# A change to a kernel

A Trainium2 kernel in raw Bass for eight cores. Each change is traced through the code before it is run; then its result is given, and at the end why.

## The inputs

From the reference program:

~~~python
kernel_name = 'mk_seq_postln_d1_jaxref_r8_e93d8a'
~~~

The reference program's inputs, by name, type and shape, before any split over the cores:

~~~text
L0_attn_x: float32 [2, 2048, 128]
L0_attn_W_in: float32 [128, 512]
L0_attn_conv_w: float32 [256, 1, 4]
L0_attn_conv_b: float32 [256]
L0_attn_W_x: float32 [256, 33]
L0_attn_A_log: float32 [256, 16]
L0_attn_D_param: float32 [256]
L0_attn_dt_bias: float32 [256]
L0_attn_W_out: float32 [256, 128]
L0_ffn_w_gate: float32 [352, 128]
L0_ffn_w_up: float32 [352, 128]
L0_ffn_w_down: float32 [128, 352]
~~~

## The kernel

This version passes the check below. Parts that the changes do not touch are left out, as marked.

~~~python
from contextlib import ExitStack
import concourse.bass as bass
from concourse import mybir
F32 = mybir.dt.float32
BF16 = mybir.dt.bfloat16
ALU = mybir.AluOpType
ACT = mybir.ActivationFunctionType
AX_X = mybir.AxisListType.X
P = 128
DM = 128
NH = 2
DI = NH * P
NS = 16
NTAP = 4
HALO = NTAP - 1
FI = 352
FJ = -(-FI // P)
FP = FJ * P
QB = 16
WCOLS = 2 * FP + FI
EPS = 1e-5
LOGIT_MAX = 40.0
MAGIC = float(2 ** 22)
LEAST = 1.5 * MAGIC
SHRINK = 1.0 - 2.0 ** -22
N_CORES = 8
T = 512
N_PRE_T = 3 * T
LEN = (T, 2 * T, T)
N_PRE = len(LEN) - 1
SEG = N_PRE
OFF = tuple(sum(LEN[:c]) for c in range(N_PRE + 1))
PIECES = tuple(n // T for n in LEN)
ALL_T = sum(LEN)
TT = T // P
GROUPS = tuple((t, t + 1) for t in range(TT))
Q_FIRST = tuple(lo * FI // QB for lo, _ in GROUPS)
VEC_STATES = ((0, 3, 8, 12), (1, 3, 8, 11, 14))
AT_TAPS = 0
AT_SEG_TAPS = 0
AT_Z = 4
AT_R = (4, 6)
AT_BC = (6, 7)
AT_LESS = (9, 9)
AT_LESS2 = (9, 11)
AT_SILU = (8, 7)
AT_DT = (11, 10)
AT_HIGH = (11, 9)
AT_MID = (12, 12)
AT_THIRD = (15, 13)
AT_CLAMP = (6, 7)
AT_SOFTPLUS = (7, 9)
AT_LAG = 10
AT_U = (11, 11)
AT_ZERO = 8
AT_TURN = 14
AT_KEEP = 1
FFN_ORDER = (0, 1, 2, 0, 0, 3, 1, 1, 2, 2, 0, 0, 3, 0, 0, 3, 1, 1, 0, 1, 0, 1, 0, 2, 3, 2, 1, 2,
             1, 2, 1, 3, 3, 2, 3, 2, 2, 0, 3, 0, 3, 0, 3, 0, 1, 0, 1, 1, 1, 2, 1, 2, 0, 2, 3, 0,
             3, 0, 3, 2, 1, 2, 1, 3, 1, 3, 2, 2, 3, 2, 3, 3, 0, 1, 0, 1, 2, 2, 3, 3, 3)
N_WEIGHT = 8
N_WIDE = N_WEIGHT // 2
N_BROW = 2
N_CROW = 3
N_PROD = 3
N_H = 3
V_PROD = ((NS - 2, 1), (NS - 1, 0), (NS - 1, 1))
N_SPLIT = 3
ROWS = N_SPLIT * 2 * NS
LOOK = 2
LAG = 2
C_LATE = 1
WARM_UP = 9
WARM_HEAD = 20
WARM_X = (16, 0, 0, 0)
WARM_H = (4, 2, 2, 0)
QSTEPS = 8
Q_ABS = 5
PACK = {}
for _name, _width in (("conv_b", NH), ("dt_bias", NH), ("D", NH), ("valid", N_PRE_T // T), ("A_log", NH * NS),
                      ("W_x", NH * (2 * NS + 1)), ("eye", P), ("pick", 2 * NS)):
    PACK[_name] = (sum(w for _, w in PACK.values()), _width)
PACK_COLS = sum(w for _, w in PACK.values())
def is_vec(c, s):
    return s in VEC_STATES[c]
def drives(c, s, half=NH - 1):
    done = sum(t < s + (half == NH - 1) for t in VEC_STATES[c]) * PIECES[c]
    return sum(len(VEC_STATES[b]) * PIECES[b] for b in range(c)) + done + (half < NH - 1)
def weighed(c, s, half=NH - 1):
    done = sum(t not in VEC_STATES[c] for t in range(s + (half == NH - 1))) * PIECES[c]
    return sum((NS - len(VEC_STATES[b])) * PIECES[b] for b in range(c)) + done + (half < NH - 1)
def sums(c, s, half=NH - 1):
    return NH * (c * NS + s) + half + 1
def last_vec(c, s):
    return max(((b, t) for b in range(N_PRE) for t in VEC_STATES[b] if (b, t) < (c, s)), default=None)
def mamba_ffn_program(nc, x_pre, x_seg, x_rows, pack, taps, w_in_d, w_out_d, w_ffn, out):
    ctx = ExitStack()
    with ctx:
        def sb(name, shape, dt=F32):
            return ctx.enter_context(nc.sbuf_tensor(name, shape, dt))
        def bank(name):
            return ctx.enter_context(nc.psum_tensor(name, [P, T], F32))
        def sem(name):
            return ctx.enter_context(nc.semaphore(name))
        packed = sb("packed", [P, PACK_COLS])
        def param(name, *shape):
            at, width = PACK[name]
            t = packed[:, at:at + width]
            return t.rearrange("p (h n) -> p h n", h=NH) if shape else t
        conv_bias, dt_b, d_skip, valid, ident, pick = (param(n) for n in ("conv_b", "dt_bias", "D", "valid", "eye", "pick"))
        a_log, w_x = param("A_log", NH), param("W_x", NH)
# ... lines 112 to 115 left out
        a_neg = sb("a_neg", [P, NH, NS])
# ... lines 117 to 126 left out
        xc = sb("xc", [P, NH, ALL_T])
        silu_z = sb("silu_z", [P, NH, T])
        pick_row = sb("pick_row", [ROWS, 2 * NS], BF16)
        neg_eye = sb("neg_eye", [(N_SPLIT - 1) * 2 * NS, 2 * NS], BF16)
        bc_rest = sb("bc_rest", [4 * NS, T])
        bc_parts = sb("bc_parts", [ROWS, ALL_T], BF16)
        dt = sb("dt", [P, NH, ALL_T])
        u = sb("u", [P, NH, ALL_T])
        lag = sb("lag", [P, NH, 1 + N_PRE_T])
        weight = sb("weight", [P, N_WEIGHT, NH * T])
        acc = sb("acc", [P, N_PRE, NH, NS])
        h0 = sb("h0", [P, NH, NS])
        y_gated = sb("y_gated", [P, NH, T])
        x_res = sb("x_res", [P, TT, DM])
        stats = sb("stats", [P, 2, TT, 6])
        mean_var = sb("mean_var", [P, 2, TT, 2])
        rstd = sb("rstd", [P, 2, TT])
        shift = sb("shift", [P, 2, TT])
        x1 = sb("x1", [P, TT, DM])
        x1_q = sb("x1_q", [P, TT, DM])
        x1_qt = sb("x1_qt", [P, T])
        gate = sb("gate", [P, TT, FI])
        hid = sb("hid", [P, TT, FI])
        w_raw = gate[:, :, :].rearrange("p t f -> p (t f)")[:, 0:WCOLS]
        w_quant = hid[:, :, :].rearrange("p t f -> p (t f)")[:, 0:3 * FP]
# ... lines 152 to 157 left out
        q_m = sb("q_m", [P, TT * FI])
        def tokens(c, piece=None):
            if piece is None:
                return slice(OFF[c], OFF[c] + LEN[c])
            return slice(OFF[c] + piece * T, OFF[c] + (piece + 1) * T)
        def h_at(s, halves):
            return lag[:, halves, s % N_H * T:(s % N_H + 1) * T]
        def prod_at(s, halves):
            return dt[:, halves, s % N_PROD * T:(s % N_PROD + 1) * T]
        def c_row_at(s):
            return xc[:, 0, s % N_CROW * T:(s % N_CROW + 1) * T]
        def weight_at(c, s, half):
            if PIECES[c] == 2:
                return weight[:, s % N_WIDE * 2 + half]
            return weight[:, s % N_WEIGHT, half * T:(half + 1) * T]
        kd_banks = ctx.enter_context(nc.psum_tensor("kd_banks", [P, 4, T], F32))
        row_banks = ctx.enter_context(nc.psum_tensor("row_banks", [P, 4, T], F32))
        def wide(banks, first):
            return banks[:, first:first + 2].rearrange("p b t -> p (b t)")
        d_banks = kd_banks[:, 2:4]
        d_bank = [kd_banks[:, 2 + half] for half in range(NH)]
# ... lines 179 to 186 left out
        def piece_of(bank, piece):
            return bank[:, piece * T:(piece + 1) * T]
        def row_bank(c, s):
            return wide(row_banks, (s + 1) % N_BROW * 2) if PIECES[c] == 2 else b_bank[s % N_BROW]
        seg_b_bank, seg_c_bank = b_bank[2:4], b_bank[0:2]
        y_bank = k_bank
        tile_first, tile_second = (*d_bank, *seg_c_bank), (*seg_b_bank, *k_bank)
        first_banks, second_banks = ([banks[lo:hi] for lo, hi in GROUPS] for banks in (tile_first, tile_second))
        def tile_at(banks, g, first=0):
            n = GROUPS[g][1] - GROUPS[g][0]
            return banks[:, first * n * P:(first + 1) * n * P]
# ... lines 198 to 236 left out
        dt_ready = sem("dt_ready")
        lag_ready = sem("lag_ready")
        u_ready = sem("u_ready")
        b_rep = sem("b_rep")
        drive_done = sem("drive_done")
        w_ready = sem("w_ready")
        z_weighted = sem("z_weighted")
        acc_done = sem("acc_done")
        h0_step = sem("h0_step")
        sb_rep = sem("sb_rep")
        sc_rep = sem("sc_rep")
        sdrive_ready = sem("sdrive_ready")
        c_ready = sem("c_ready")
        h_ready = sem("h_ready")
        prod_ready = sem("prod_ready")
        v_prod_ready = sem("v_prod_ready")
        summed = sem("summed")
        y_ready = sem("y_ready")
        out_done = [sem(f"out_done{p}") for p in range(len(GROUPS))]
        bn = [[sem(f"bn{i}_{p}") for p in range(len(GROUPS))] for i in range(2)]
        mv = [[sem(f"mv{i}_{p}") for p in range(len(GROUPS))] for i in range(2)]
        var = [[sem(f"var{i}_{p}") for p in range(len(GROUPS))] for i in range(2)]
        shift_ready = [[sem(f"shift_ready{i}_{p}") for p in range(len(GROUPS))] for i in range(2)]
        rstd_ready = [[sem(f"rstd_ready{i}_{p}") for p in range(len(GROUPS))] for i in range(2)]
        normed = [[sem(f"normed{i}_{p}") for p in range(len(GROUPS))] for i in range(2)]
        qx = [sem(f"qx{p}") for p in range(len(GROUPS))]
        qx_turned = [sem(f"qx_turned{p}") for p in range(len(GROUPS))]
        qxt = [sem(f"qxt{p}") for p in range(len(GROUPS))]
        gate_done = [sem(f"gate_done{t}") for t in range(TT)]
        gate_ready = [sem(f"gate_ready{t}") for t in range(TT)]
# ... lines 267 to 276 left out
        def _(sp):
            first = T + HALO
            for half in range(NH):
                at = slice(half * P, (half + 1) * P)
                sp.dma_start(w_in[:, at], w_in_d[:, at]).then_inc(conv_loaded[half], 16)
                sp.dma_start(taps_bc[:, at, :], taps[:, at, :].broadcast_to([P, P, NTAP])).then_inc(conv_loaded[half], 16)
                if half == 0:
                    sp.dma_start(pre_t[:, 0:first], x_pre[:, 0:first]).then_inc(first_loaded, 16)
                    sp.dma_start(packed[:, :], pack).then_inc(loaded, 16)
            sp.dma_start(w_raw[:, :], w_ffn).then_inc(ffn_loaded, 16)
            sp.dma_start(w_out[:, :, :], w_out_d).then_inc(ffn_loaded, 16)
            sp.dma_start(pre_t[:, first:], x_pre[:, first:]).then_inc(x_loaded, 16)
            sp.dma_start(seg_t[:, :], x_seg).then_inc(x_loaded, 16)
            sp.dma_start(w_in[:, DI:], w_in_d[:, DI:]).then_inc(x_loaded, 16)
            sp.dma_start(x_res[:, :, :], x_rows.rearrange("(t p) d -> p t d", p=P)).then_inc(res_loaded, 16)
            for (lo, hi), last_norm in zip(GROUPS, normed[1]):
                sp.wait_ge(last_norm, hi - lo)
                sp.dma_start(out[lo * P:hi * P, :].rearrange("(t p) d -> p t d", p=P),
                             out_rows[:, lo:hi]).then_inc(stored, 16)
            sp.wait_ge(stored, 16 * len(GROUPS))
        @block.tensor
        def _(pe):
# ... lines 299 to 321 left out
            def z(half):
                pe.wait_ge(acc_done, sums(*last_vec(1, AT_Z + 1)))
                mm(d_bank[half], w_in[:, DI + half * P:DI + (half + 1) * P], seg_t[:, HALO:HALO + T],
                   start=True, stop=True).then_inc(z_done, 1)
            def r(c, piece):
                if c == 0:
                    pe.wait_ge(loaded, 16)
                pe.wait_ge(xc_ready, (c + 1) * NH)
                for half in range(NH):
                    last = mm(piece_of(r_bank[c], piece), w_x[:, half, 2 * NS:2 * NS + 1].broadcast_to([P, P]),
                              xc[:, half, tokens(c, piece)], start=half == 0, stop=half == NH - 1)
                last.then_inc(r_done, 1)
            def bc(c, piece):
                if c == 0:
                    pe.wait_ge(w_valid_ready, 1)
                for half in range(NH):
                    by = w_x[:, half, 0:2 * NS] if c == SEG else w_valid[:, OFF[c] // T + piece, half]
                    last = mm(piece_of(bc_bank[c], piece)[0:2 * NS], by, xc[:, half, tokens(c, piece)],
                              start=half == 0, stop=half == NH - 1)
                last.then_inc(bc_done, 1)
            def less(c, part):
                if c == 1 and part == 1:
                    pe.wait_ge(neg_ready, 1)
                pe.wait_ge(bc_part, (c - 1) * (N_SPLIT - 1) + part + 1)
                taken = slice((part - 1) * 2 * NS, part * 2 * NS)
                for piece in range(PIECES[c]):
                    last = mm(piece_of(bc_bank[c], piece)[0:2 * NS], neg_eye[taken, :], bc_parts[taken, tokens(c, piece)],
                              start=False, stop=True, skip_group_check=True)
                last.then_inc(rest_done, 1)
            def row_read(c, s):
                if is_vec(c, s):
                    pe.wait_ge(drive_done, drives(c, s))
                else:
                    pe.wait_ge(acc_done, sums(c, s))
            def stay_warm(bank, products):
                last = None
                for _ in range(products):
                    last = mm(bank, zeros[:, 0:P], zeros[:, 0:bank.shape[-1]], start=True, stop=True)
                return last
            def zero_r():
                pe.wait_ge(dt_ready, 2 * NH)
                for piece in range(PIECES[1]):
                    last = stay_warm(piece_of(zero_bank[1], piece), 1)
                last.then_inc(d_zeroed, 1)
            def row(c, s):
                if s == 0:
                    pe.wait_ge(bc_ready, c + 1)
# ... lines 369 to 381 left out
            def turn_weights(n):
                pe.wait_ge(wq, QSTEPS)
                if n == 0:
                    pe.wait_ge(dt_ready, (SEG + 1) * NH)
                if n == 1:
                    pe.wait_ge(bc_ready, SEG + 1)
                if n == 2:
                    pe.wait_ge(w_kept, 1)
                for j in range(FJ):
                    last = turn(k_bank[n % 2][:, j * P:(j + 1) * P],
                                w_quant[:, (n * FJ + j) * P:(n * FJ + j + 1) * P], ident)
                last.then_inc(w_turned, 1)
# ... lines 394 to 420 left out
            for s in range(NS):
                if s + N_BROW < NS:
                    row(1, s + N_BROW)
                if s == AT_SEG_TAPS: conv(SEG, 0, 0, range(0, 2))
                if s == AT_SEG_TAPS + 1: conv(SEG, 0, 0, range(2, 4))
                if s == AT_SEG_TAPS + 2: conv(SEG, 1, 0, range(0, 2))
                if s == AT_SEG_TAPS + 3: conv(SEG, 1, 0, range(2, 4))
                if s == AT_Z:
                    z(0)
                    z(1)
                if s == AT_R[1]: r(SEG, 0)
                if s == AT_BC[1]: bc(SEG, 0)
                if s == AT_LESS[1]: less(SEG, 1)
                if s == AT_LESS2[1]: less(SEG, 2)
                if s == AT_TURN:
                    for part in range(3):
                        turn_weights(part)
            def seg_rows(s):
                for banks, first, at, read, reads, done in ((seg_b_bank, 0, s, sdrive_ready, NH, sb_rep),
                                                            (seg_c_bank, 2, NS + s, c_ready, 1, sc_rep)):
                    if s < 2:
                        row_read(N_PRE - 1, NS - N_BROW + first // 2)
                    else:
                        pe.wait_ge(read, (s - 1) * reads)
                    mm(banks[s % 2][:, :], pick_row[:, at:at + 1].broadcast_to([ROWS, P]), bc_parts[:, tokens(SEG)],
                       start=True, stop=True).then_inc(done, 1)
            def skip():
                pe.wait_ge(w_kept, 3)
                pe.wait_ge(skip_ready, 1)
                for half in range(NH):
                    mm(y_bank[half][:, :], skip_diag[:, half], xc[:, half, tokens(SEG)], start=True, stop=False)
            def add(s, half):
                if (s, half) in V_PROD:
                    pe.wait_ge(v_prod_ready, V_PROD.index((s, half)) + 1)
                else:
                    pe.wait_ge(prod_ready, s + 1)
                mm(y_bank[half][:, :], ident, prod_at(s, half), start=False,
                   stop=s == NS - 1).then_inc(summed, 1)
            def out_proj(g):
                pe.wait_ge(y_ready, g + 1)
                pe.wait_ge(h_ready, NH * NS)
                pe.wait_ge(c_ready, NS)
                mm(out_at[g], ident, x_res[:, g], start=True, stop=False)
                for half in range(NH):
                    last = mm(out_at[g], y_gated[:, half, g * P:(g + 1) * P], w_out[:, half], start=False,
                              stop=half == NH - 1)
                last.then_inc(out_done[g], 1)
            def turn_qx(g):
                lo, hi = GROUPS[g]
                pe.wait_ge(qx[g], QSTEPS)
                for t in range(lo, hi):
                    last = turn(turn_x_at[g][:, (t - lo) * P:(t - lo + 1) * P], x1_q[:, t], ident)
                last.then_inc(qx_turned[g], 1)
            def gate_proj(g):
                lo, hi = GROUPS[g]
                pe.wait_ge(qxt[g], 1)
                for t in range(lo, hi):
                    mm(gate_at[g][t - lo], x1_qt[:, t * P:(t + 1) * P], gate_t[:, 0:FI],
                       start=True, stop=True).then_inc(gate_done[t], 1)
            def up_proj(g):
                lo, hi = GROUPS[g]
                pe.wait_ge(sdrive_ready, NH * NS)
                pe.wait_ge(y_ready, len(GROUPS))
                for t in range(lo, hi):
                    mm(up_at[g][t - lo], x1_qt[:, t * P:(t + 1) * P], up_t[:, 0:FI],
                       start=True, stop=True).then_inc(up_done[t], 1)
            def add_x1(g):
                pe.wait_ge(hid_ready[g], 1)
                mm(down_at[g], ident, x1[:, g], start=True, stop=False)
            def turn_qh(g):
                pe.wait_ge(qh[g], QSTEPS)
                for j in range(FJ):
                    last = turn(turn_h_at[g][:, j * P:(j + 1) * P], hid_q[:, g, j * P:(j + 1) * P], ident)
                last.then_inc(qh_turned[g], 1)
            def down(g):
                pe.wait_ge(qht[g], 1)
                for j in range(FJ):
                    last = mm(down_at[g], hid_qt[:, j, g * P:(g + 1) * P], down_t[:, j], start=False, stop=j == FJ - 1)
                last.then_inc(down_done[g], 1)
            pe.wait_ge(bc_ready, SEG + 1)
            for s in range(LOOK):
                seg_rows(s)
# ... lines 503 to 514 left out
            for g in range(len(GROUPS)):
                out_proj(g)
            pe.wait_ge(y_ready, len(GROUPS))
            stay_warm(second_banks[-1][-1][:, :], WARM_X[0])
            turn_qx(0)
# ... lines 520 to 542 left out
        def _(act):
            fn = nc.scalar.activation
            def exp_tables():
                nc.scalar.preload_act_table_set("natural_log_exp_and_others")
            exp_tables()
            act.wait_ge(loaded, 16)
            fn(a_neg[:, :, :], a_log, ACT.Exp).then_inc(a_done, 1)
            act.wait_ge(a_done, 1)
            nc.scalar.mul(a_neg[:, :, :], a_neg[:, :, :], -1.0).then_inc(a_done, 1)
            def silu_x(c, half):
                act.wait_ge(conv_done[half], c + 1)
                fn(xc[:, half, tokens(c)], conv_bank[c][half], ACT.Silu, bias=conv_bias[:, half:half + 1]).then_inc(xc_ready, 1)
            def silu_of_z(half):
                act.wait_ge(z_done, half + 1)
                fn(silu_z[:, half], d_bank[half], ACT.Silu).then_inc(z_ready, 1)
            def take_bc(c, part):
                if part == 0:
                    act.wait_ge(bc_done, sum(PIECES[0:c + 1]))
                else:
                    act.wait_ge(rest_done, (c - 1) * (N_SPLIT - 1) + part)
                nc.scalar.copy(bc_parts[part * 2 * NS:(part + 1) * 2 * NS, tokens(c)],
                               bc_bank[c][0:2 * NS]).then_inc(bc_part if part < N_SPLIT - 1 else bc_ready, 1)
            def log_exp(c):
                e = [dt[:, half, tokens(c)] for half in range(NH)]
                for half in range(NH):
                    act.wait_ge(v_ready, c * NH + half + 1)
                    fn(e[half], e[half], ACT.Exp).then_inc(sp_exp, 1)
                for half in range(NH):
                    act.wait_ge(sp_exp, c * NH + half + 1)
                    fn(e[half], e[half], ACT.Ln, bias=1.0).then_inc(sp_ln, 1)
            def weights(c, s):
                if c == 0 and s >= N_WEIGHT:
                    act.wait_ge(acc_done, sums(0, s - N_WEIGHT))
                if c == 1 and s < N_WIDE:
                    act.wait_ge(acc_done, sums(0, NS - N_WEIGHT + 2 * s + 1))
                if c == 1 and s >= N_WIDE:
                    act.wait_ge(acc_done, sums(1, s - N_WIDE))
                for half in range(NH):
                    if s == 0:
                        act.wait_ge(lag_ready, c * NH + half + 1)
                    fn(weight_at(c, s, half), lag[:, half, tokens(c)], ACT.Exp,
                       scale=a_neg[:, half, s:s + 1]).then_inc(w_ready, 1)
            def keep_weights(n):
                act.wait_ge(w_turned, n + 1)
                to = (gate_t[:, :], up_t[:, :], down_t[:, :, :].rearrange("p j d -> p (j d)"))[n]
                nc.scalar.copy(to, k_bank[n % 2][:, 0:FP]).then_inc(w_kept, 1)
            silu_x(0, 0)
            act.wait_ge(wq, Q_ABS - 1)
            fn(q_m[:, 0:WCOLS], q_n[:, 0:WCOLS], ACT.Abs, scale=MAGIC).then_inc(wq, 1)
            silu_x(0, 1)
            nc.scalar.copy(pick_row[:, :], pick[0:ROWS, :]).then_inc(pick_ready, 1)
            exp_tables()
            log_exp(0)
            act.wait_ge(bc_high, 1)
            nc.scalar.copy(bc_parts[2 * NS:4 * NS, tokens(0)], bc_rest[2 * NS:4 * NS, 0:LEN[0]]).then_inc(bc_mid, 1)
            act.wait_ge(a_done, 2)
            for c in range(N_PRE):
                for s in range(NS):
# ... lines 601 to 610 left out
                        log_exp(n)
                    if s == AT_HIGH[c]: take_bc(n, 0)
                    if s == AT_MID[c]: take_bc(n, 1)
                    if s == AT_THIRD[c]: take_bc(n, 2)
            def seg_step(s):
                if s == 0:
                    act.wait_ge(dt_ready, (SEG + 1) * NH)
                if s < N_WEIGHT:
                    act.wait_ge(acc_done, sums(N_PRE - 1, NS - N_WIDE + s // 2))
                else:
                    act.wait_ge(h_ready, NH * (s - N_WEIGHT + 1))
                for half in range(NH):
                    fn(weight_at(SEG, s, half), dt[:, half, tokens(SEG)], ACT.Exp,
                       scale=a_neg[:, half, s:s + 1]).then_inc(w_ready, 1)
            def take_c(s):
                act.wait_ge(sc_rep, s + 1)
                if s >= N_CROW:
                    act.wait_ge(prod_ready, s - N_CROW + 1)
                nc.scalar.copy(c_row_at(s), seg_c_bank[s % 2][:, :]).then_inc(c_ready, 1)
            def norm_apply(g, which):
                act.wait_ge(rstd_ready[which][g], 1)
                act.wait_ge(shift_ready[which][g], 1)
                rows, to = ((out_at, x1), (down_at, out_rows))[which]
                fn(to[:, g], rows[g], ACT.Identity, bias=shift[:, which, g:g + 1],
                   scale=rstd[:, which, g:g + 1]).then_inc(normed[which][g], 1)
            def magnitude(q, n, to):
                act.wait_ge(q, Q_ABS - 1)
                fn(to, n, ACT.Abs, scale=MAGIC).then_inc(q, 1)
            def abs_x(g):
                at = slice(Q_FIRST[g] * QB, Q_FIRST[g] * QB + DM)
                magnitude(qx[g], q_n[:, at], q_m[:, at])
            def abs_h(g):
                at = slice(Q_FIRST[g] * QB, Q_FIRST[g] * QB + FI)
                magnitude(qh[g], q_n[:, at], q_m[:, at])
            def keep_qx(g):
                act.wait_ge(qx_turned[g], 1)
                nc.scalar.copy(x1_qt[:, g * P:(g + 1) * P], turn_x_at[g]).then_inc(qxt[g], 1)
            def silu_gate(g):
                act.wait_ge(gate_done[g], 1)
                fn(gate[:, g], gate_at[g][0], ACT.Silu).then_inc(gate_ready[g], 1)
            def keep_qh(g):
                act.wait_ge(qh_turned[g], 1)
                nc.scalar.copy(hid_qt[:, :, g * P:(g + 1) * P],
                               turn_h_at[g].rearrange("p (j t) -> p j t", t=P)).then_inc(qht[g], 1)
            for s in range(NS):
                seg_step(s)
                if s == AT_KEEP:
                    for part in range(3):
                        keep_weights(part)
                if s >= C_LATE:
                    take_c(s - C_LATE)
            nc.scalar.preload_act_table_set("silu_and_others")
            for s in range(NS - C_LATE, NS):
                take_c(s)
            norm_apply(0, 0)
            norm_apply(1, 0)
            abs_x(0)
            norm_apply(2, 0)
            norm_apply(3, 0)
            abs_x(1)
            keep_qx(0)
            abs_x(2)
            silu_gate(0)
            keep_qx(1)
            abs_x(3)
            silu_gate(1)
# ... lines 677 to 690 left out
            norm_apply(2, 1)
        def quantise(engine, ops, step, q, src, tiles, width, dst, first=0):
            blocks = tiles * width // QB
            n_, m_ = (t[:, first * QB:(first + blocks) * QB] for t in (q_n, q_m))
            scale, inv = (t[:, first:first + blocks] for t in (q_scale, q_inv))
            def spread(t):
                return t.unsqueeze(2).broadcast_to([P, blocks, QB])
            def by_block(t):
                return t.rearrange("p (b k) -> p b k", k=QB)
            if step > 1:
                engine.wait_ge(q, step - 1)
            if step == 1:
                ops.tensor_reduce(scale, by_block(src), AX_X, ALU.max, apply_absolute_value=True).then_inc(q, 1)
            if step == 2:
                ops.tensor_scalar(scale, scale, 1.0 / 6.0, 1e-12, ALU.mult, ALU.max).then_inc(q, 1)
            if step == 3:
                ops.reciprocal(inv, scale).then_inc(q, 1)
            if step == 4:
                ops.scalar_tensor_tensor(by_block(n_), by_block(src), SHRINK, spread(inv), ALU.mult,
                                         ALU.mult).then_inc(q, 1)
            if step == 6:
                ops.scalar_tensor_tensor(n_, m_, LEAST, n_, ALU.max, ALU.subtract).then_inc(q, 1)
            if step == 7:
                ops.scalar_tensor_tensor(n_, m_, LEAST, n_, ALU.max, ALU.subtract).then_inc(q, 1)
            if step == 8:
                ops.tensor_tensor(dst, n_.rearrange("p (t b k) -> p t b k", t=tiles, k=QB),
                                spread(scale).rearrange("p (t b) k -> p t b k", t=tiles), ALU.mult).then_inc(q, 1)
        def quantise_hid(engine, ops, g, step):
            lo, hi = GROUPS[g]
            if step == 1:
                for t in range(lo, hi):
                    engine.wait_ge(hid_ready[t], 1)
            quantise(engine, ops, step, qh[g], hid[:, lo:hi].rearrange("p t f -> p (t f)"), hi - lo, FI,
                     hid_q[:, lo:hi, 0:FI].rearrange("p t (b k) -> p t b k", k=QB), Q_FIRST[g])
        @block.vector
        def _(vec):
            V = nc.vector
            def quantise_weights(step):
                if step == 1:
                    vec.wait_ge(ffn_loaded, 16 * n_ffn_loads)
                quantise(vec, V, step, wq, w_raw, 1, WCOLS, w_quant[:, 0:WCOLS].rearrange("p (t b k) -> p t b k", t=1, k=QB))
            def quantise_x1(g, step):
                lo, hi = GROUPS[g]
                if step == 1:
                    vec.wait_ge(normed[0][g], hi - lo)
                quantise(vec, V, step, qx[g], x1[:, lo:hi].rearrange("p t d -> p (t d)"), hi - lo, DM,
                         x1_q[:, lo:hi].rearrange("p t (b k) -> p t b k", k=QB), Q_FIRST[g])
            def clamp(c):
                vec.wait_ge(r_done, sum(PIECES[0:c + 1]))
                for half in range(NH):
                    V.tensor_scalar(dt[:, half, tokens(c)], r_bank[c], dt_b[:, half:half + 1], LOGIT_MAX,
                                    ALU.add, ALU.min).then_inc(v_ready, 1)
            def softplus(c):
                for half in range(NH):
                    vec.wait_ge(sp_ln, c * NH + half + 1)
                    V.scalar_tensor_tensor(dt[:, half, tokens(c)], r_bank[c], dt_b[:, half:half + 1],
                                           dt[:, half, tokens(c)], ALU.add, ALU.max).then_inc(dt_ready, 1)
            def run_lag(c):
                if c == 0:
                    vec.wait_ge(lag0_ready, 1)
                vec.wait_ge(d_zeroed, c + 1)
                for half in range(NH):
                    vec.wait_ge(dt_ready, c * NH + half + 1)
                    if c > 0:
                        vec.wait_ge(lag_ready, (c - 1) * NH + half + 1)
                    V.tensor_tensor_scan(lag[:, half, 1 + OFF[c]:1 + OFF[c] + LEN[c]], zero_bank[c],
                                         dt[:, half, tokens(c)], lag[:, half, OFF[c]:OFF[c] + 1],
                                         ALU.max, ALU.add).then_inc(lag_ready, 1)
            def drive_step(c, s, half):
                if half == 0:
                    vec.wait_ge(b_rep, c * NS + s + 1)
                    vec.wait_ge(u_ready, c + 1)
                    if (c, s) == (0, VEC_STATES[0][0]):
                        vec.wait_ge(lag_ready, NH)
# ... lines 765 to 770 left out
                if PIECES[c] == 1:
                    row = row_bank(c, s).unsqueeze(1).broadcast_to([P, NH, T])
                    V.tensor_tensor(drive_banks[c], u[:, :, tokens(c)], row, ALU.mult).then_inc(drive_done, 1)
                else:
                    if half == 1:
                        vec.wait_ge(acc_done, sums(c, s, 0))
                    V.tensor_tensor(drive_wide, u[:, half, tokens(c)], row_bank(c, s),
                                    ALU.mult).then_inc(drive_done, 1)
            def sum_half(c, s, half):
                if is_vec(c, s):
                    vec.wait_ge(w_ready, sums(c, s, half))
                    vec.wait_ge(drive_done, drives(c, s, half if PIECES[c] == 2 else NH - 1))
                    by = drive_wide if PIECES[c] == 2 else drive_banks[c][:, half]
                else:
                    vec.wait_ge(b_rep, c * NS + s + 1)
                    vec.wait_ge(z_weighted, weighed(c, s, half if PIECES[c] == 2 else NH - 1))
                    by = row_bank(c, s)
                w = weight_at(c, s, half)
                V.scalar_tensor_tensor(w, w, 1.0, by, ALU.mult, ALU.mult,
                                       accum_out=acc[:, c, half, s:s + 1]).then_inc(acc_done, 1)
            def first_state():
                vec.wait_ge(acc_done, NH * NS * N_PRE)
                V.tensor_tensor(h0[:, :, :], acc[:, 0], acc[:, 1], ALU.add).then_inc(h0_step, 1)
            def seg_drive_step(s, half):
                if s == 0 and half == 0:
                    vec.wait_ge(u_ready, SEG + 1)
                    vec.wait_ge(acc_done, sums(*last_vec(SEG, 0)))
                vec.wait_ge(sb_rep, s + 1)
                if s > 0:
                    vec.wait_ge(h_ready, NH * (s - 1) + half + 1)
                V.tensor_tensor(d_bank[half], u[:, half, tokens(SEG)], seg_b_bank[s % 2],
                                ALU.mult).then_inc(sdrive_ready, 1)
            def scan_step(s, half):
                if s == 0 and half == 0:
                    vec.wait_ge(h0_step, 1)
                if half == 0 and s >= N_H:
                    vec.wait_ge(prod_ready, s - N_H + 1)
                vec.wait_ge(w_ready, sums(SEG, s, half))
                vec.wait_ge(sdrive_ready, NH * s + half + 1)
                V.tensor_tensor_scan(h_at(s, half), weight_at(SEG, s, half), d_bank[half],
                                     h0[:, half, s:s + 1], ALU.mult, ALU.add).then_inc(h_ready, 1)
            def weigh_h(s, half):
                vec.wait_ge(c_ready, s + 1)
                vec.wait_ge(h_ready, NH * s + half + 1)
                vec.wait_ge(summed, NH * (s - N_PROD + 1))
                V.tensor_tensor(prod_at(s, half), h_at(s, half), c_row_at(s), ALU.mult).then_inc(v_prod_ready, 1)
            def gate_y(g):
                vec.wait_ge(summed, NH * NS)
                vec.wait_ge(z_ready, NH)
                at = slice(GROUPS[g][0] * P, GROUPS[g][1] * P)
                for half in range(NH):
                    last = V.tensor_tensor(y_gated[:, half, at], y_bank[half][:, at], silu_z[:, half, at], ALU.mult)
                last.then_inc(y_ready, 1)
            def norm_stats(g, which):
                vec.wait_ge((out_done, down_done)[which][g], 1)
                V.bn_stats(stats[:, which, g], (out_at, down_at)[which][g]).then_inc(bn[which][g], 1)
            def norm_aggregate(g, which):
                vec.wait_ge(bn[which][g], 1)
                for t in range(*GROUPS[g]):
                    last = V.bn_aggr(mean_var[:, which, t], stats[:, which, t])
                last.then_inc(mv[which][g], 1)
            def norm_apply_last(g):
                vec.wait_ge(rstd_ready[1][g], 1)
                V.tensor_scalar(out_rows[:, g], down_at[g], mean_var[:, 1, g, 0:1], rstd[:, 1, g:g + 1],
                                ALU.subtract, ALU.mult).then_inc(normed[1][g], 1)
            def hidden(g, t):
                vec.wait_ge(up_done[t], 1)
                vec.wait_ge(gate_ready[t], 1)
                V.tensor_tensor(hid[:, t], gate[:, t], up_at[g][t - GROUPS[g][0]], ALU.mult).then_inc(hid_ready[t], 1)
            def ffn_step(g, step):
                if step == 0: gate_y(g)
                if step == 1: norm_stats(g, 0)
                if step == 2: norm_aggregate(g, 0)
                if 3 <= step < 7: quantise_x1(g, step - 2)
                if 7 <= step < 10: quantise_x1(g, step - 1)
                if step == 10: hidden(g, g)
                if 11 <= step < 15: quantise_hid(vec, V, g, step - 10)
                if 15 <= step < 18: quantise_hid(vec, V, g, step - 9)
                if step == 18: norm_stats(g, 1)
                if step == 19: norm_aggregate(g, 1)
                if step == 20: norm_apply_last(g)
# ... lines 852 to 861 left out
            last.then_inc(skip_ready, 1)
            V.tensor_scalar(neg_eye[:, :], pick[0:(N_SPLIT - 1) * 2 * NS, :], -1.0, None, ALU.mult).then_inc(neg_ready, 1)
            for n in range(N_PRE_T // T):
                last = V.tensor_scalar(w_valid[:, n], w_x[:, :, 0:2 * NS], valid[:, n:n + 1], None, ALU.mult)
# ... lines 866 to 890 left out
            for s in range(NS):
                sum_half(1, s, 0)
                if is_vec(1, s):
                    drive_step(1, s, 1)
                elif s + 1 < NS and is_vec(1, s + 1):
                    drive_step(1, s + 1, 0)
                sum_half(1, s, 1)
                if s == AT_CLAMP[1]: clamp(SEG)
                if s == AT_SOFTPLUS[1]: softplus(SEG)
            for half in range(NH):
                seg_drive_step(0, half)
            first_state()
            for s in range(NS):
                for half in range(NH):
                    scan_step(s, half)
                if s + 1 < NS:
                    for half in range(NH):
                        seg_drive_step(s + 1, half)
            for s, half in V_PROD:
                weigh_h(s, half)
            reached = [0] * len(GROUPS)
            for g in FFN_ORDER:
                ffn_step(g, reached[g])
                reached[g] += 1
        @block.gpsimd
        def _(pool):
            G = nc.gpsimd
            G.memset(zeros[:, :], 0.0).then_inc(zeros_ready, 1)
# ... lines 919 to 922 left out
            def dt_times_x(c):
                pool.wait_ge(dt_ready, (c + 1) * NH)
                pool.wait_ge(xc_ready, (c + 1) * NH)
                to, step, x = (t[:, :, tokens(c)] for t in (u, dt, xc))
                G.tensor_tensor(to, step, x, ALU.mult).then_inc(u_ready, 1)
            def weigh_u(c, s):
                pool.wait_ge(u_ready, c + 1)
                if PIECES[c] == 1:
                    pool.wait_ge(w_ready, sums(c, s))
                    w = weight[:, s % N_WEIGHT].rearrange("p (h t) -> p h t", h=NH)
                    G.tensor_tensor(w, w, u[:, :, tokens(c)], ALU.mult).then_inc(z_weighted, 1)
                    return
                for half in range(NH):
                    pool.wait_ge(w_ready, sums(c, s, half))
                    w = weight_at(c, s, half)
                    G.tensor_tensor(w, w, u[:, half, tokens(c)], ALU.mult).then_inc(z_weighted, 1)
            def weigh_h(s):
                pool.wait_ge(c_ready, s + 1)
                pool.wait_ge(h_ready, NH * (s + 1))
                if s >= N_PROD:
                    pool.wait_ge(summed, NH * (s - N_PROD + 1))
                halves = [half for half in range(NH) if (s, half) not in V_PROD]
                if halves:
                    at = slice(halves[0], halves[-1] + 1)
                    row = c_row_at(s).unsqueeze(1).broadcast_to([P, len(halves), T])
                    G.tensor_tensor(prod_at(s, at), h_at(s, at), row, ALU.mult).then_inc(prod_ready, 1)
            def inverse_deviation(g, which):
                lo, hi = GROUPS[g]
                pool.wait_ge(mv[which][g], 1)
                to = rstd[:, which, lo:hi]
                G.tensor_tensor(to, mean_var[:, which, lo:hi, 1], eps[:, lo:hi], ALU.add).then_inc(var[which][g], 1)
                pool.wait_ge(var[which][g], 1)
                G.tensor_tensor(to, to, minus_half[:, lo:hi], ALU.pow).then_inc(rstd_ready[which][g], 1)
                if (g, which) != (len(GROUPS) - 1, 1):
                    pool.wait_ge(rstd_ready[which][g], 1)
                    G.tensor_scalar(shift[:, which, lo:hi], mean_var[:, which, lo:hi, 0], rstd[:, which, lo:hi], -1.0,
                                    ALU.mult, ALU.mult).then_inc(shift_ready[which][g], 1)
            pool.wait_ge(fills, 4)
            dt_times_x(0)
            for c in range(N_PRE):
                for s in range(NS):
                    if not is_vec(c, s):
                        weigh_u(c, s)
                    if s == AT_U[c]: dt_times_x(c + 1)
            for s in range(NS):
                weigh_h(s)
            for g in range(len(GROUPS)):
                inverse_deviation(g, 0)
            for g in range(len(GROUPS)):
                inverse_deviation(g, 1)
def kernel(**inputs):
    import numpy as np
    from concourse import bacc
    from concourse.bass_utils import run_bass_kernel_spmd
    arrays = {n.removeprefix("L0_"): np.asarray(a) for n, a in inputs.items()}
    x = arrays["attn_x"]
    n_seq, seq_len, _ = x.shape
    quarters = seq_len // T
    assert seq_len == N_PRE_T + T and n_seq * quarters == N_CORES
    def by_channel(a):
        return a.reshape(NH, P, -1).transpose(1, 0, 2).reshape(P, -1)
# ... lines 984 to 996 left out
    pick[0:N_SPLIT * 2 * NS] = np.tile(np.eye(2 * NS, dtype=np.float32), (N_SPLIT, 1))
# ... lines 998 to 1015 left out
    args = [nc.dram_tensor("in_" + n, in_maps[0][n].shape, F32, kind="ExternalInput").ap() for n in order]
    out = nc.dram_tensor("out", (T, DM), F32, kind="ExternalOutput").ap()
# ... lines 1018 to 1022 left out
~~~

## The check

Each version is built for the chip and then run in the instruction-level simulator with its race detector on. The run must end, and the outputs must be finite and agree with the reference within bounds. A version can fail by a data race, a semaphore race, a deadlock, NaN or inf, wrong values, a read of memory that it has not written, or a refusal by the build. The simulator fills memory that was never written with NaN and refuses most reads of bytes that still belong to an earlier tile.

## Change 1, to the kernel above

~~~diff
--- before.py
+++ after.py
@@ -54,7 +54,6 @@
 AT_U = (11, 11)
 AT_ZERO = 8
 AT_TURN = 14
-AT_KEEP = 1
 FFN_ORDER = (0, 1, 2, 0, 0, 3, 1, 1, 2, 2, 0, 0, 3, 0, 0, 3, 1, 1, 0, 1, 0, 1, 0, 2, 3, 2, 1, 2,
              1, 2, 1, 3, 3, 2, 3, 2, 2, 0, 3, 0, 3, 0, 3, 0, 1, 0, 1, 1, 1, 2, 1, 2, 0, 2, 3, 0,
              3, 0, 3, 2, 1, 2, 1, 3, 1, 3, 2, 2, 3, 2, 3, 3, 0, 1, 0, 1, 2, 2, 3, 3, 3)
@@ -64,12 +63,14 @@
 N_CROW = 3
 N_PROD = 3
 N_H = 3
-V_PROD = ((NS - 2, 1), (NS - 1, 0), (NS - 1, 1))
+V_PROD = ((NS - 1, 1),)
+POOL_DRIVES = (2, 5, 8, 11, 13)
+DRIVE_EARLY = 2
+B_EARLY = 2
 N_SPLIT = 3
 ROWS = N_SPLIT * 2 * NS
 LOOK = 2
 LAG = 2
-C_LATE = 1
 WARM_UP = 9
 WARM_HEAD = 20
 WARM_X = (16, 0, 0, 0)
@@ -91,6 +92,10 @@
     return sum((NS - len(VEC_STATES[b])) * PIECES[b] for b in range(c)) + done + (half < NH - 1)
 def sums(c, s, half=NH - 1):
     return NH * (c * NS + s) + half + 1
+def seg_drives(s, half=NH - 1):
+    return NH * sum(t not in POOL_DRIVES for t in range(s)) + (half + 1) * (s not in POOL_DRIVES)
+def pool_drives(s):
+    return sum(t <= s for t in POOL_DRIVES)
 def last_vec(c, s):
     return max(((b, t) for b in range(N_PRE) for t in VEC_STATES[b] if (b, t) < (c, s)), default=None)
 def mamba_ffn_program(nc, x_pre, x_seg, x_rows, pack, taps, w_in_d, w_out_d, w_ffn, out):
@@ -136,6 +141,8 @@
         weight = sb("weight", [P, N_WEIGHT, NH * T])
         acc = sb("acc", [P, N_PRE, NH, NS])
         h0 = sb("h0", [P, NH, NS])
+        b_row = sb("b_row", [P, 2, T])
+        pool_drive = sb("pool_drive", [P, 2, NH, T])
         y_gated = sb("y_gated", [P, NH, T])
         x_res = sb("x_res", [P, TT, DM])
         stats = sb("stats", [P, 2, TT, 6])
@@ -246,6 +253,8 @@
         sb_rep = sem("sb_rep")
         sc_rep = sem("sc_rep")
         sdrive_ready = sem("sdrive_ready")
+        b_row_ready = sem("b_row_ready")
+        pdrive_ready = sem("pdrive_ready")
         c_ready = sem("c_ready")
         h_ready = sem("h_ready")
         prod_ready = sem("prod_ready")
@@ -436,13 +445,16 @@
                     for part in range(3):
                         turn_weights(part)
             def seg_rows(s):
-                for banks, first, at, read, reads, done in ((seg_b_bank, 0, s, sdrive_ready, NH, sb_rep),
-                                                            (seg_c_bank, 2, NS + s, c_ready, 1, sc_rep)):
+                for banks, first, at, done in ((seg_b_bank, 0, s, sb_rep), (seg_c_bank, 2, NS + s, sc_rep)):
                     if s < 2:
                         row_read(N_PRE - 1, NS - N_BROW + first // 2)
+                    elif first == 2:
+                        pe.wait_ge(c_ready, s - 1)
+                    elif s - 2 in POOL_DRIVES:
+                        pe.wait_ge(b_row_ready, pool_drives(s - 2))
                     else:
-                        pe.wait_ge(read, (s - 1) * reads)
-                    mm(banks[s % 2][:, :], pick_row[:, at:at + 1].broadcast_to([ROWS, P]), bc_parts[:, tokens(SEG)],
+                        pe.wait_ge(sdrive_ready, seg_drives(s - 2))
+                    mm(banks[s % 2], pick_row[:, at:at + 1].broadcast_to([ROWS, P]), bc_parts[:, tokens(SEG)],
                        start=True, stop=True).then_inc(done, 1)
             def skip():
                 pe.wait_ge(w_kept, 3)
@@ -453,7 +465,7 @@
                 if (s, half) in V_PROD:
                     pe.wait_ge(v_prod_ready, V_PROD.index((s, half)) + 1)
                 else:
-                    pe.wait_ge(prod_ready, s + 1)
+                    pe.wait_ge(prod_ready, NH * s + half + 1)
                 mm(y_bank[half][:, :], ident, prod_at(s, half), start=False,
                    stop=s == NS - 1).then_inc(summed, 1)
             def out_proj(g):
@@ -479,7 +491,8 @@
                        start=True, stop=True).then_inc(gate_done[t], 1)
             def up_proj(g):
                 lo, hi = GROUPS[g]
-                pe.wait_ge(sdrive_ready, NH * NS)
+                pe.wait_ge(sdrive_ready, seg_drives(NS - 1))
+                pe.wait_ge(b_row_ready, len(POOL_DRIVES))
                 pe.wait_ge(y_ready, len(GROUPS))
                 for t in range(lo, hi):
                     mm(up_at[g][t - lo], x1_qt[:, t * P:(t + 1) * P], up_t[:, 0:FI],
@@ -620,12 +633,21 @@
                 else:
                     act.wait_ge(h_ready, NH * (s - N_WEIGHT + 1))
                 for half in range(NH):
-                    fn(weight_at(SEG, s, half), dt[:, half, tokens(SEG)], ACT.Exp,
-                       scale=a_neg[:, half, s:s + 1]).then_inc(w_ready, 1)
+                    to = weight_at(SEG, s, half)
+                    if s in POOL_DRIVES:
+                        act.wait_ge(h_ready, NH * (s - 1) + half + 1)
+                        to = d_bank[half]
+                    fn(to, dt[:, half, tokens(SEG)], ACT.Exp, scale=a_neg[:, half, s:s + 1]).then_inc(w_ready, 1)
+            def take_b(s):
+                act.wait_ge(sb_rep, s + 1)
+                n = pool_drives(s) - 1
+                if n >= 2:
+                    act.wait_ge(pdrive_ready, n - 1)
+                nc.scalar.copy(b_row[:, n % 2], seg_b_bank[s % 2]).then_inc(b_row_ready, 1)
             def take_c(s):
                 act.wait_ge(sc_rep, s + 1)
                 if s >= N_CROW:
-                    act.wait_ge(prod_ready, s - N_CROW + 1)
+                    act.wait_ge(prod_ready, NH * (s - N_CROW + 1))
                 nc.scalar.copy(c_row_at(s), seg_c_bank[s % 2][:, :]).then_inc(c_ready, 1)
             def norm_apply(g, which):
                 act.wait_ge(rstd_ready[which][g], 1)
@@ -652,16 +674,19 @@
                 act.wait_ge(qh_turned[g], 1)
                 nc.scalar.copy(hid_qt[:, :, g * P:(g + 1) * P],
                                turn_h_at[g].rearrange("p (j t) -> p j t", t=P)).then_inc(qht[g], 1)
+            seg_step(0)
+            seg_step(1)
+            for part in range(3):
+                keep_weights(part)
             for s in range(NS):
-                seg_step(s)
-                if s == AT_KEEP:
-                    for part in range(3):
-                        keep_weights(part)
-                if s >= C_LATE:
-                    take_c(s - C_LATE)
+                if s + B_EARLY in POOL_DRIVES: take_b(s + B_EARLY)
+                if s >= 2:
+                    take_c(s - 1)
+                    seg_step(s)
+                if s == 0:
+                    take_c(0)
             nc.scalar.preload_act_table_set("silu_and_others")
-            for s in range(NS - C_LATE, NS):
-                take_c(s)
+            take_c(NS - 1)
             norm_apply(0, 0)
             norm_apply(1, 0)
             abs_x(0)
@@ -803,11 +828,16 @@
             def scan_step(s, half):
                 if s == 0 and half == 0:
                     vec.wait_ge(h0_step, 1)
-                if half == 0 and s >= N_H:
-                    vec.wait_ge(prod_ready, s - N_H + 1)
+                if s >= N_H:
+                    vec.wait_ge(prod_ready, NH * (s - N_H) + half + 1)
                 vec.wait_ge(w_ready, sums(SEG, s, half))
-                vec.wait_ge(sdrive_ready, NH * s + half + 1)
-                V.tensor_tensor_scan(h_at(s, half), weight_at(SEG, s, half), d_bank[half],
+                if s in POOL_DRIVES:
+                    vec.wait_ge(pdrive_ready, pool_drives(s))
+                    w, drive = d_bank[half], pool_drive[:, pool_drives(s) % 2, half]
+                else:
+                    vec.wait_ge(sdrive_ready, seg_drives(s, half))
+                    w, drive = weight_at(SEG, s, half), d_bank[half]
+                V.tensor_tensor_scan(h_at(s, half), w, drive,
                                      h0[:, half, s:s + 1], ALU.mult, ALU.add).then_inc(h_ready, 1)
             def weigh_h(s, half):
                 vec.wait_ge(c_ready, s + 1)
@@ -903,7 +933,7 @@
             for s in range(NS):
                 for half in range(NH):
                     scan_step(s, half)
-                if s + 1 < NS:
+                if s + 1 < NS and s + 1 not in POOL_DRIVES:
                     for half in range(NH):
                         seg_drive_step(s + 1, half)
             for s, half in V_PROD:
@@ -936,16 +966,20 @@
                     pool.wait_ge(w_ready, sums(c, s, half))
                     w = weight_at(c, s, half)
                     G.tensor_tensor(w, w, u[:, half, tokens(c)], ALU.mult).then_inc(z_weighted, 1)
-            def weigh_h(s):
+            def weigh_h(s, half):
                 pool.wait_ge(c_ready, s + 1)
-                pool.wait_ge(h_ready, NH * (s + 1))
+                pool.wait_ge(h_ready, NH * s + half + 1)
                 if s >= N_PROD:
-                    pool.wait_ge(summed, NH * (s - N_PROD + 1))
-                halves = [half for half in range(NH) if (s, half) not in V_PROD]
-                if halves:
-                    at = slice(halves[0], halves[-1] + 1)
-                    row = c_row_at(s).unsqueeze(1).broadcast_to([P, len(halves), T])
-                    G.tensor_tensor(prod_at(s, at), h_at(s, at), row, ALU.mult).then_inc(prod_ready, 1)
+                    pool.wait_ge(summed, NH * (s - N_PROD) + half + 1)
+                G.tensor_tensor(prod_at(s, half), h_at(s, half), c_row_at(s), ALU.mult).then_inc(prod_ready, 1)
+            def drive_own(s):
+                n = pool_drives(s)
+                pool.wait_ge(u_ready, SEG + 1)
+                pool.wait_ge(b_row_ready, n)
+                if n > 2:
+                    pool.wait_ge(h_ready, NH * (POOL_DRIVES[n - 3] + 1))
+                row = b_row[:, (n - 1) % 2].unsqueeze(1).broadcast_to([P, NH, T])
+                G.tensor_tensor(pool_drive[:, n % 2], u[:, :, tokens(SEG)], row, ALU.mult).then_inc(pdrive_ready, 1)
             def inverse_deviation(g, which):
                 lo, hi = GROUPS[g]
                 pool.wait_ge(mv[which][g], 1)
@@ -965,7 +999,11 @@
                         weigh_u(c, s)
                     if s == AT_U[c]: dt_times_x(c + 1)
             for s in range(NS):
-                weigh_h(s)
+                if s + DRIVE_EARLY in POOL_DRIVES:
+                    drive_own(s + DRIVE_EARLY)
+                for half in range(NH):
+                    if (s, half) not in V_PROD:
+                        weigh_h(s, half)
             for g in range(len(GROUPS)):
                 inverse_deviation(g, 0)
             for g in range(len(GROUPS)):
~~~

### Trace

1. Hunks in order:
- Constants: `AT_KEEP` and `C_LATE` go. `V_PROD` shrinks to `((15, 1),)`. `POOL_DRIVES = (2, 5, 8, 11, 13)`, `DRIVE_EARLY = 2` and `B_EARLY = 2` are new.
- Helpers `seg_drives` and `pool_drives`.
- SBUF `b_row` [P, 2, 512] and `pool_drive` [P, 2, 2, 512].
- Semaphores `b_row_ready`, `pdrive_ready`.
- PE `seg_rows`: new waits before the B row; the C row still waits on `c_ready`.
- PE `add`: `prod_ready` counted by half. PE `up_proj`: two waits for the B banks.
- ACT `seg_step`: pool states put their weights in `d_bank`. New `take_b`. `take_c` counts `prod_ready` by half. The ACT loop is reordered.
- Vector `scan_step`: other operands for pool states, new counts. `seg_drive_step` is skipped for pool states.
- Pool `weigh_h` by half, new `drive_own`, new loop.

2. Space and operands. `b_row` takes 2*512*4 = 4096 bytes and `pool_drive` 2*2*512*4 = 8192 bytes per partition. The total cannot be formed because some allocations are left out. The printed large ones (weight 32 KiB; xc, dt and u 16 KiB each; lag 12 KiB) come to 92 KiB, and nothing printed points near 208 KiB. `drive_own` reads `u` and `b_row` and writes `pool_drive`, all in SBUF, so GpSimd never touches PSUM. The ACT write to `d_bank` is fp32, which the PSUM page of the Trainium skill allows. The pool-state scan has `d_bank` as its only PSUM tensor input. Legal.

3. Drive counts. `seg_drives(0)` = 2, `seg_drives(1)` = 4, `seg_drives(2)` = 4, `seg_drives(3)` = 6, and `seg_drives(14)` = 2*10 + 2 - 0: the states below 14 outside the tuple are 0, 1, 3, 4, 6, 7, 9, 10, 12, nine of them, so the value is 18 + 2 = 20. That corrects the ten. `seg_drives(15)` = 22, which equals 11 non-pool states times two. `up_proj` uses `seg_drives(NS - 1)` = 22 and `b_row_ready` 5, both reachable.

4. Does the weight written into `d_bank` collide with a scan? For s = 2, ACT does `act.wait_ge(h_ready, NH * (s - 1) + half + 1)`, 3 or 4, which is scan (1, half), the last reader of that bank. Scan 2 waits `w_ready` `sums(SEG, 2, half)`. The next writer is `seg_drive_step(3, half)`, which waits `h_ready` NH*2 + half + 1, or 5 and 6. That line closes it.

5. `pool_drive` slots. State 2 has n = 1, slot 1; state 5 has n = 2, slot 0; state 8 has n = 3, slot 1, after `h_ready` NH*(POOL_DRIVES[0] + 1) = 6, both scans of state 2. The scan reads `pool_drives(s) % 2`, the same slot. For 13, n = 5: it waits on `POOL_DRIVES[2]` = 8, `h_ready` 18. `b_row` slot (n-1)%2 matches the writer's n%2 with n one less; the third copy (ACT n = 2) waits `pdrive_ready` 1. Closed.

6. Products by half. The Pool issues 31 products, state by state. `add` waits NH*s + half + 1, up to 31 at (15, 0); (15, 1) waits `v_prod_ready` 1. `scan_step(3, half)` waits `prod_ready` half + 1, the product that read that h slot. `take_c(3)` waits 2, both readers of C row 0. `take_c(15)` waits 26. Vector's `weigh_h(15, 1)` waits `summed` 2*(15-3+1) = 26, covering (12, 1). Counts agree.

7. Now the ACT order against PE. ACT before the loop: `seg_step(0)`, `seg_step(1)`, three `keep_weights`. Iteration 0: 0 + 2 = 2 is in `POOL_DRIVES`, so `take_b(2)` waits `sb_rep` 3, then comes `take_c(0)`. PE must have issued the B row of `seg_rows(2)`. Before it lies the C row of `seg_rows(1)`, which waits only on `row_read`, and the B row of state 2 waits `sdrive_ready` 2, from `seg_drive_step(0, ...)`. No dependence on `take_c(0)`, so this first trip goes through. PE then waits `c_ready` 1 for the C row of state 2, and `take_c(0)` supplies it.

8. Iteration 1: 3 is not a pool state and s < 2, so nothing is issued. Iteration 2: 4 is not a pool state; `take_c(1)` makes `c_ready` 2, given `sc_rep` 2; `seg_step(2)` follows after scan 1. Those scans need drives 0 and 1, and both B rows are from the two calls at the start. PE takes `seg_rows(3)`: B waits `seg_drives(1)` = 4, C waits `c_ready` 2. Then `seg_rows(4)`: B waits `b_row_ready` 1, which `take_b(2)` gave. Its C row runs `pe.wait_ge(c_ready, s - 1)`, that is 3.

9. Who gives the third `c_ready`? Only `take_c` increments it, and the third call is `take_c(2)`, issued in iteration 3. But iteration 3 opens with `if s + B_EARLY in POOL_DRIVES: take_b(s + B_EARLY)`: 5 is in the tuple, so `take_b(5)` runs first and executes `act.wait_ge(sb_rep, s + 1)`, `sb_rep` 6. The sixth increment is the B row of `seg_rows(5)`.

10. Can that B row go ahead of the C row of state 4? `seg_rows` runs the tuple with B first and C second in each call, and the PE stream has its waits in program order. Five calls give only `sb_rep` 5. The PE loop after `for s in range(LOOK)` is left out (lines 503 to 514) and the diff does not alter it; the C bank parity and counts presuppose ascending states. With states ascending, PE stands at `c_ready` >= 3 with value 2, `sb_rep` at 5; ACT stands at `sb_rep` >= 6, with `take_c(2)` behind it. Neither has another producer. This is a cycle on every schedule.

11. Remaining places. The same pattern repeats in iteration 6 (`take_b(8)` before `take_c(5)`), 9 and 11. On the Pool, `drive_own(5)` at its s = 3 would wait for `b_row_ready` 2, which never comes, so it is a follower of the cycle. The states up to there have their accesses ordered by the waits in steps 4 to 6, and no earlier race shows in them.

12. Forecast: the two-engine cycle of steps 9 and 10 is certain and comes ahead of anything else found. ACT waits for the B row of state 5, PE waits for the copy of the C row of state 2, and the run stops there. The lines left out are the only reservation.

Verdict before the run: it deadlocks (chance of passing: 4 in 100).

### Result

The version deadlocked.

~~~text
DeadlockException: Deadlock detected!
simulate(): machine quiescent with 44 timeline(s) still parked — deadlock:
  core 0 I-1219: parked on SemWait { wait: SyncWait { sync_type: semaphore, id: 140, ant_name: Some("w_ready"), wait_mode: sem_ge_imm, wait_value: Some(71), wait_reg: None }, receive_overhead_ns: 11 }
  core 0 I-1671: parked on SemWait { wait: SyncWait { sync_type: semaphore, id: 149, ant_name: Some("c_ready"), wait_mode: sem_ge_imm, wait_value: Some(3), wait_reg: None }, receive_overhead_ns: 8 }
  core 0 I-288: parked on SemWait { wait: SyncWait { sync_type: semaphore, id: 149, ant_name: Some("c_ready"), wait_mode: sem_ge_imm, wait_value: Some(3), wait_reg: None }, receive_overhead_ns: 29 }
  core 0 I-65: parked on SemWait { wait: SyncWait { sync_type: semaphore, id: 203, ant_name: Some("normed1_0"), wait_mode: sem_ge_imm, wait_value: Some(1), wait_reg: None }, receive_overhead_ns: 0 }
[cut]
~~~

## Trying a fix

Step 9 found this fault, and step 10 closes the cycle. In the printed lines, `w_ready` 71 is `sums(SEG, 3, 0)`, awaited by `scan_step(3, 0)`; `c_ready` 3 fits PE's C row of state 4 and Pool's `weigh_h(2, 0)`. ACT's own `sb_rep` 6 entry is cut.

~~~diff
--- before.py
+++ after.py
@@ -680,5 +680,4 @@
                 keep_weights(part)
             for s in range(NS):
-                if s + B_EARLY in POOL_DRIVES: take_b(s + B_EARLY)
                 if s >= 2:
                     take_c(s - 1)
@@ -686,4 +685,5 @@
                 if s == 0:
                     take_c(0)
+                if s + B_EARLY in POOL_DRIVES: take_b(s + B_EARLY)
             nc.scalar.preload_act_table_set("silu_and_others")
             take_c(NS - 1)
~~~

In iteration 3 ACT now issues `take_c(2)` and `seg_step(3)` before `take_b(5)`, so PE can pass the C row of state 4 and reach the B row of state 5. Iterations 6, 9 and 11 follow alike; `take_b(13)` needs `c_ready` 11, already supplied by `take_c(10)`. No count, slot or space total changes. The remaining risk is the left-out PE loop, where an `add` or a late race could still hide. Chance of passing: 86 in 100.

The patched version passed the check.

The run confirms that the patched order finishes with correct outputs and no reported race; it was not run on a chip. The patch cures the fault and keeps the change's pool drives. It gives up the early place of the B copies, which now follow the exponentials of `seg_step(s)`; by the printed waits, a place between `take_c(s - 1)` and `seg_step(s)` would also break the cycle, but it was not run. The move behind `take_c(0)` was not tested alone.

## Why change 1 failed

The deciding rule comes from the code: on one in-order engine, a wait must not precede the only increment that its producer needs first. Before the change ACT made no B copy: Vector read the B rows, and `take_c` waited for no later B row. A chip would hang too (not run): the Trainium skill's page on debugging hangs lists unsatisfiable semaphore waits as a cause.

The trace in hindsight. The forecast was right, and by the real cause: steps 9 and 10 decided it. Step 11 is false where it says "`drive_own(5)` at its s = 3 would wait for `b_row_ready` 2": Pool stops earlier, at s = 2, in `weigh_h(2, 0)`, so it never reaches `drive_own(5)`. Step 10 assumed ascending states in the left-out PE loop. The pass of the patched version agrees with that, though the loop stays unprinted. It also shows the repeats named in step 11 cured, since `take_b(8)`, `take_b(11)` and `take_b(13)` now follow `take_c(5)`, `take_c(8)` and `take_c(10)`. No second fault showed.

To carry over. When a new copy that waits for a later row is placed ahead of an existing copy on the same engine, check whether the producing engine must first pass a wait that only the existing copy can satisfy, using real counts at a middle trip as well as the first.
